# A change to a kernel

A Trainium2 kernel in raw Bass. Each change is traced through the code before it is run; then its result is given, and at the end why.

## The inputs

From the reference program:

~~~python
kernel_name = 'mk_xattn_ffn_d1_seqx_r4_f78b94'
~~~

The reference program's inputs, by name, type and shape:

~~~text
x: float32 [4, 512, 256]
ctx_1024: float32 [4, 1024, 256]
mask_BxS2_ik0: int32 [4, 1024]
L0_xattn_w_q: float32 [256, 256]
L0_xattn_w_k: float32 [256, 256]
L0_xattn_w_v: float32 [256, 256]
L0_xattn_w_o: float32 [256, 256]
L0_ffn_ln1_weight: float32 [256]
L0_ffn_ln1_bias: float32 [256]
L0_ffn_ln2_weight: float32 [256]
L0_ffn_ln2_bias: float32 [256]
L0_ffn_qkv_weight: float32 [384, 256]
L0_ffn_proj_weight: float32 [256, 256]
L0_ffn_router_weight: float32 [8, 256]
L0_ffn_moe_w1: float32 [8, 256, 512]
L0_ffn_moe_w2: float32 [8, 512, 256]
~~~

## The kernel

This version passes the check below. Parts that the changes do not touch are left out, as marked.

~~~python
import numpy as np
import concourse.bass as bass
from concourse import mybir
from contextlib import ExitStack
F32 = mybir.dt.float32
F32R = mybir.dt.float32r
BF16 = mybir.dt.bfloat16
I32 = mybir.dt.int32
ALU = mybir.AluOpType
ACT = mybir.ActivationFunctionType
AX = mybir.AxisListType
P = 128
B, SQ, SK, D = 4, 512, 1024, 256
H, DK = 16, 16
KC = D // P
QT, KT = SQ // P, SK // P
NT = B * QT
EPS = 1e-5
MASKED = -10000.0
HH = H // 2
UNITS = 2 * B
CD = D // HH
QUADS = 2 * UNITS
GROUPS = QUADS * KT
PIECE_RUNS = ((0, 3), (1, 2), (2, 1))
R_MASK = sum(n for _, n in PIECE_RUNS) * DK
R_MAX = R_MASK + 2
R_ALL = R_MAX + 3
MASK_PARTS = (-39936.0, -64.0)
assert sum(MASK_PARTS) == MASKED * DK ** 0.5
def attention_jobs():
    def proj(b):
        jobs = [("xT", b)] + [("q", b, j) for j in range(QT)] + [("trq", b)]
        for g in range(2):
            jobs += [("kv", b, g * 4 + j) for j in range(4)] + [("trk", b, g)]
        return jobs
    def maxes(quad):
        return [("max", quad, h, qt) for h in range(4) for qt in range(QT)] + [("mxt", quad)]
    cost = {"xT": 1.5, "q": .85, "kv": 1.4, "trq": 2., "trk": 2., "max": 1.13, "mxt": 2.}
    before = proj(0) + maxes(0)
    places = [[] for _ in range(GROUPS)]
    for b in range(B):
        work = maxes(4 * b + 1)
        if b + 1 < B:
            coming = proj(b + 1)[1:]
            second = maxes(4 * b + 2)
            work += second[:4] + coming[:10] + second[4:] + coming[10:] + maxes(4 * b + 3) + maxes(4 * b + 4)
        else:
            work += maxes(4 * b + 2) + maxes(4 * b + 3)
        first = max(32 * b - LEAD, 0)
        last = 32 * b + 32 - LEAD if b + 1 < B else GROUPS - 8 - LEAD
        total, spent = sum(cost[j[0]] for j in work), 0.0
        for j in work:
            places[first + int(spent / total * (last - first))].append(j)
            spent += cost[j[0]]
    for quad in range(QUADS - 1):
        places[8 * quad + 9].append(("out", quad))
    for b in range(B - 1):
        places[32 * b + 3].insert(0, ("xT", b + 1))
        places[32 * b + 33].append(("oT", b))
        places[32 * b + 34].insert(0, ("oP", b))
    after = [("out", QUADS - 1), ("oT", B - 1), ("oP", B - 1)]
    jobs = before + [j for now in places for j in now] + after
    index = {j: n for n, j in enumerate(jobs)}
    for b in range(B - 1):
        assert index[("oT", b)] < index[("oP", b)] < index.get(("xT", b + 2), len(jobs))
        assert index[("xT", b + 1)] < index[("q", b + 1, 0)] and index[("xT", b + 1)] < index[("out", 4 * b)]
    return index, before, places, after
LEAD = 4
def cross_attention(nc, ctx, io, xt, wide, narrow, values):
    index, before, places, after = attention_jobs()
    jobs = sorted(index, key=index.get)
    def sb(name, shape, dt):
        return ctx.enter_context(nc.sbuf_tensor(name, shape, dt))
    def sem(name):
        return ctx.enter_context(nc.semaphore(name))
# ... lines 77 to 81 left out
    mcol_i = sb("mcol_i", [P, B * KT], I32)
    mcol = sb("mcol", [P, B * KT], F32)
    kcos = sb("kcos", [P, 2, KT, CD], F32)
    ksin = sb("ksin", [P, 2, KT, CD], F32)
    mcoef = sb("mcoef", [2 * B, 1], F32)
    mrow = sb("mrow", [2 * B, SK], BF16)
# ... lines 88 to 99 left out
    pieces = sb("pieces", [P, 2, 3, KC, 512], BF16)
    rest = sb("rest", [P, KC, 512], F32)
# ... lines 102 to 106 left out
    NP = 7
    probs = sb("probs", [P, NP, SQ], F32)
    wraw = {w: probs[:, n, :].rearrange("p (k d) -> p k d", k=KC) for n, w in enumerate("qkvo")}
    mrow_i = probs[0:2 * B, 4:6, :].rearrange("r a n -> r (a n)").bitcast(I32)
# ... lines 111 to 116 left out
    q_dram = nc.dram_tensor("q_pieces", [B, 3, KC, P, SQ], BF16, kind="Internal").ap()
    m_dram = nc.dram_tensor("m_pieces", [QUADS, 4, 3, SQ], BF16, kind="Internal").ap()
    k_dram = nc.dram_tensor("k_pieces", [B, 3, KC, P, SK], BF16, kind="Internal").ap()
    x_in = [sem(f"x_in{b}") for b in range(B)]
    w_in, tab_in, c_in = sem("w_in"), sem("tab_in"), sem("c_in")
    ones_set, ones_in = sem("ones_set"), sem("ones_in")
    stack_in = [sem(f"stack_in{i}") for i in range(3)]
    maxrow_in, maxrow_out = [sem(f"maxrow_in{i}") for i in range(2)], sem("maxrow_out")
    pieces_out = [sem(f"pieces_out{i}") for i in range(2)]
    w_split, c_high, c_split, mask_set = sem("w_split"), sem("c_high"), sem("c_split"), sem("mask_set")
    var_set, std_set, xn_set, values_prepared = sem("var_set"), sem("std_set"), sem("xn_set"), sem("values_prepared")
    dve_step = sem("dve_step")
    pe_done, dve_done, act_done, pool_done = sem("pe_done"), sem("dve_done"), sem("act_done"), sem("pool_done")
    score_ready, exp_done, pv_done, outT_set = sem("score_ready"), sem("exp_done"), sem("pv_done"), sem("outT_set")
    STACK = 16 * (2 * len(PIECE_RUNS) + 1)
    SPLIT = ("xT", "trq", "trk", "mxt", "oT")
    ACT_KINDS = SPLIT + ("kv",)
    POOL_KINDS = ("q", "kv", "trq", "trk")
    PIECED = ("trq", "trk")
    def act_count(n):
        return sum(j[0] in ACT_KINDS for j in jobs[:n + 1])
    def pool_count(n):
        return sum(j[0] in POOL_KINDS for j in jobs[:n + 1])
    def last_before(n, kinds):
        return max((m for m in range(n) if jobs[m][0] in kinds), default=-1)
    high_context = {("trk", b, 1): 2 * b + 2 for b in range(B - 1)}
    high_context |= {("mxt", max(4 * b - 1, 0)): 2 * b + 3 for b in range(B - 1)}
    def tile_number(j):
        return j[1] * (QT + KT) + (j[2] if j[0] == "q" else QT + j[2])
    def transposed_by(tile):
        b, r = divmod(tile, QT + KT)
        return index[("trq", b) if r < QT else ("trk", b, (r - QT) // 4)]
    def piece_job(j):
        return 3 * j[1] + (0 if j[0] == "trq" else 1 + j[2])
    def pieces_stored(last, i):
        return sum(t % 2 == i for t in range(last + 1))
    block = ctx.enter_context(nc.Block())
    @block.sync
    def _(sp):
        def load_x(b):
            sp.dma_start(xt[:, QT * b:QT * b + QT, :],
                         io["x"][SQ * b:SQ * b + SQ, :].rearrange("(t p) d -> p t d", p=P)).then_inc(x_in[b], 16)
        def load_context(i):
            if i > 0:
                sp.wait_ge(c_split, i)
            sp.dma_start(craw[:, :, :], io["ctxT"][:, 512 * i:512 * i + 512].rearrange("(k p) t -> p k t", p=P)).then_inc(c_in, 16)
        def load_stack(u):
            b, c = divmod(u, 2)
            if u >= 3:
                sp.wait_ge(score_ready, 64 * (u - 2))
            row = 0
            for piece, n in PIECE_RUNS:
                rows = slice(row, row + DK * n)
                sp.dma_start(qst[u % 3][rows, :, :].rearrange("r h t -> r (h t)"),
                             q_dram[b, piece, c].rearrange("(d h) t -> d (h t)", h=HH)
                             .unsqueeze(0).to_broadcast([n, DK, HH * SQ])).then_inc(stack_in[u % 3], 16)
                sp.dma_start(kst[u % 3][rows, :, :].rearrange("r h t -> r (h t)"),
                             k_dram[b, 0:n, c].rearrange("a (d h) t -> a d (h t)", h=HH)).then_inc(stack_in[u % 3], 16)
                row += DK * n
            sp.dma_start(kst[u % 3][R_MASK:R_MAX, :, :],
                         mrow[2 * b:2 * b + 2, :].unsqueeze(1).to_broadcast([2, HH, SK])).then_inc(stack_in[u % 3], 16)
        def load_max_rows(quad):
            u, h = quad // 2, 4 * (quad % 2)
            sp.wait_ge(dve_done, index[("mxt", quad)] + 1)
            sp.dma_start(m_dram[quad], mxp[:, :, :]).then_inc(maxrow_out, 16)
            sp.wait_ge(maxrow_out, 16 * (quad + 1))
            if quad >= 2:
                sp.wait_ge(score_ready, 32 * (quad - 2) + 1)
            sp.dma_start(qst[u % 3][R_MAX:R_ALL, h:h + 4, :], m_dram[quad].rearrange("h a t -> a h t")).then_inc(maxrow_in[quad % 2], 16)
        def store_pieces(j):
            sp.wait_ge(pool_done, pool_count(index[j]))
            dst = q_dram[j[1]] if j[0] == "trq" else k_dram[j[1]][:, :, :, 512 * j[2]:512 * j[2] + 512]
            sp.dma_start(dst.rearrange("a c p t -> p (a c) t"),
                         pieces[:, piece_job(j) % 2, :, :, :].rearrange("p a c t -> p (a c) t")).then_inc(pieces_out[piece_job(j) % 2], 16)
        def stacks(b):
            store_pieces(("trq", b))
            store_pieces(("trk", b, 0))
            store_pieces(("trk", b, 1))
            for i in range(2):
                sp.wait_ge(pieces_out[i], 16 * pieces_stored(3 * b + 2, i))
            load_stack(2 * b)
            load_stack(2 * b + 1)
        load_x(0)
        load_context(0)
        for dst, name in ((ident[:, :], "ident"), (mcol_i[:, :], "mask_col"), (mrow_i, "mask_row"), (mcoef[:, :], "mask_coef")):
            sp.dma_start(dst, io[name]).then_inc(tab_in, 16)
        sp.dma_start(cos[:, :, :], io["cos"]).then_inc(tab_in, 16)
        sp.dma_start(sin[:, :, :], io["sin"]).then_inc(tab_in, 16)
        for b in range(1, B):
            load_x(b)
        load_context(1)
        load_context(2)
        sp.wait_ge(ones_in, 6 * 16)
        sp.wait_ge(mask_set, 1)
        stacks(0)
        load_max_rows(0)
        load_context(3)
        for b in range(B):
            load_max_rows(4 * b + 1)
            load_max_rows(4 * b + 2)
            if b + 1 < B:
                stacks(b + 1)
                if b + 2 < B:
                    load_context(2 * b + 4)
                load_max_rows(4 * b + 3)
                if b + 2 < B:
                    load_context(2 * b + 5)
                load_max_rows(4 * b + 4)
        load_max_rows(QUADS - 1)
    @block.gpsimd
    def _(pool):
        nc.gpsimd.memset(ones[:, :], 1.0).then_inc(ones_set, 1)
        for i in range(3):
            for st, n in ((qst[i], HH), (kst[i], 2 * HH)):
                pool.wait_ge(ones_set, 1)
                pool.dma_start(st[R_MASK:R_ALL, :, :].rearrange("r h (a n) -> r (h a) n", n=512),
                               ones[0:R_ALL - R_MASK, :].unsqueeze(1).to_broadcast([R_ALL - R_MASK, n, 512])).then_inc(ones_in, 16)
        def split_context(i):
            part = slice(512 * (i % 2), 512 * (i % 2) + 512)
            pool.wait_ge(c_high, i + 1)
            nc.gpsimd.tensor_tensor(c_lo[:, :, part], craw[:, :, :], c_hi[:, :, part].bitcast(F32), ALU.subtract).then_inc(c_split, 1)
        split_context(0)
        split_context(1)
        for i in range(2):
            nc.gpsimd.memset(vaug[i][:, :, :, DK:DK + 1], 1.0).then_inc(values_prepared, 1)
        def job(j):
            n, kind = index[j], j[0]
            if kind not in POOL_KINDS:
                if j in high_context:
                    split_context(high_context[j])
                return
            pool.wait_ge(dve_done, n + 1)
            if kind in ("q", "kv"):
                r = tile_number(j)
                nc.gpsimd.tensor_tensor(roped[:, r % 8, :], roped[:, r % 8, :], rope_b[:, r % 2, :], ALU.add).then_inc(pool_done, 1)
                return
            i = piece_job(j) % 2
            nc.gpsimd.tensor_tensor(pieces[:, i, 2, :, :], rest[:, :, :], pieces[:, i, 1, :, :], ALU.subtract).then_inc(pool_done, 1)
            if j in high_context:
                split_context(high_context[j])
        for j in jobs:
            job(j)
    @block.scalar
    def _(act):
        for w in "qkvo":
            act.dma_start(wraw[w], io["w" + w].rearrange("(k p) n -> p k n", p=P)).then_inc(w_in, 16)
        for i, tiles in enumerate((slice(0, QT), slice(QT, NT))):
            act.wait_ge(var_set, i + 1)
            nc.scalar.activation(std[:, tiles], varc[:, tiles], ACT.Sqrt).then_inc(std_set, 1)
        def job(j):
            n, kind = index[j], j[0]
            if kind not in ACT_KINDS:
                return
            act.wait_ge(pe_done, n + 1)
            src = wide[n % 2]
            if kind == "kv":
                b, kt = j[1:]
                if kt == 0:
                    if b < 2:
                        act.wait_ge(values_prepared, 3)
                    else:
                        act.wait_ge(pv_done, 32 * (b - 1))
                nc.scalar.activation(vaug[b % 2][:, kt, :, 0:DK],
                                     src[:, 1, 0:D].rearrange("p (h d) -> p h d", h=H), ACT.Copy).then_inc(act_done, 1)
                return
            if kind in ("xT", "oT"):
                m = last_before(n, ("q", "oP"))
                if m >= 0:
                    act.wait_ge(pe_done, m + 1)
                dst, src = xT_hi[:, :, :], src[:, :, :]
            elif kind in ("trq", "trk"):
                if piece_job(j) >= 2:
                    act.wait_ge(pieces_out[piece_job(j) % 2], 16 * (piece_job(j) // 2))
                dst, src = pieces[:, piece_job(j) % 2, 0, :, :], src[:, :, :]
            else:
                if j[1] > 0:
                    act.wait_ge(maxrow_out, 16 * j[1])
                dst, src = mxp[:, 0, :], src[0:4, 0, :]
            nc.scalar.activation(dst, src, ACT.Copy).then_inc(act_done, 1)
        def exponential(g, hq):
            n = 4 * g + hq
            act.wait_ge(score_ready, n + 1)
            if n >= NP:
                act.wait_ge(pv_done, (n - NP) // 4 + 1)
            nc.scalar.activation(probs[:, n % NP, :], narrow[n % 3][:, :], ACT.Exp, scale=DK ** -0.5).then_inc(exp_done, 1)
        def take_out(quad):
            act.wait_ge(pv_done, 8 * (quad + 1))
            if quad >= 1:
                act.wait_ge(pe_done, index[("out", quad - 1)] + 1)
            nc.scalar.activation(outT[:, :], values[:, :], ACT.Copy).then_inc(outT_set, 1)
        for j in before:
            job(j)
        for g in range(GROUPS):
            now = places[g]
            exponential(g, 0)
            exponential(g, 1)
            for j in now[0:1]:
                job(j)
            exponential(g, 2)
# ... lines 316 to 326 left out
    def _(dve):
        steps = [0]
        def step(ins):
            steps[0] += 1
            ins.then_inc(dve_step, 1)
        def settle():
            dve.wait_ge(dve_step, steps[0])
        nc.vector.memset(values[:, :], 0.0).then_inc(values_prepared, 1)
        def statistics(batches):
            for b in batches:
                dve.wait_ge(x_in[b], 16)
                for t in range(QT * b, QT * b + QT):
                    step(nc.vector.bn_stats(stats[:, t, :], xt[:, t, :]))
            settle()
            tiles = slice(QT * batches[0], QT * batches[-1] + QT)
            for t in range(tiles.start, tiles.stop):
                step(nc.vector.bn_aggr(mv[:, t, :], stats[:, t, :]))
            settle()
            nc.vector.tensor_scalar_add(varc[:, tiles], mv[:, tiles, 1], EPS).then_inc(var_set, 1)
        def deviations(i, tiles):
            dve.wait_ge(std_set, i + 1)
            step(nc.vector.reciprocal(rstd[:, tiles], std[:, tiles]))
            settle()
        def split_weight(w):
            step(nc.vector.tensor_copy(w_hi[w][:, :, :], wraw[w]))
            settle()
            nc.vector.tensor_tensor(w_lo[w][:, :, :], wraw[w], w_hi[w][:, :, :].bitcast(F32), ALU.subtract).then_inc(w_split, 1)
        def key_tables(b):
            for out, table in ((kcos, cos), (ksin, sin)):
                step(nc.vector.tensor_tensor(out[:, b % 2, :, :], table[:, :, :],
                                             mcol[:, KT * b:KT * b + KT].unsqueeze(2).to_broadcast([P, KT, CD]), ALU.mult))
        def normalise(b):
            for t in range(QT):
                nc.vector.tensor_scalar(xn[:, t, :], xt[:, QT * b + t, :], mv[:, QT * b + t, 0:1],
                                        rstd[:, QT * b + t:QT * b + t + 1], ALU.subtract, ALU.mult).then_inc(xn_set, 1)
        def high_part(i):
            b, g = divmod(i, 2)
            dve.wait_ge(c_in, 16 * (i + 1))
            if b > 0:
                dve.wait_ge(pe_done, index[("kv", b - 1, 4 * g + 3)] + 1)
            nc.vector.tensor_copy(c_hi[:, :, 512 * g:512 * g + 512], craw[:, :, :]).then_inc(c_high, 1)
        statistics([0])
        dve.wait_ge(w_in, 64)
        split_weight("q")
        deviations(0, slice(0, QT))
        normalise(0)
        high_part(0)
        split_weight("k")
        split_weight("v")
        statistics(list(range(1, B)))
        dve.wait_ge(tab_in, 96)
        step(nc.vector.tensor_scalar(mcol[:, :], mcol_i[:, :], 0.0, None, ALU.not_equal))
        nc.vector.tensor_scalar(mrow[:, :], mrow_i, 0.0, mcoef[:, 0:1], ALU.is_equal, ALU.mult).then_inc(mask_set, 1)
        high_part(1)
        settle()
        key_tables(0)
        split_weight("o")
        deviations(1, slice(QT, NT))
        def job(j):
            n, kind = index[j], j[0]
            slot = wide[n % 2]
            dve.wait_ge(pe_done, n + 1)
            if kind in SPLIT:
                dve.wait_ge(act_done, act_count(n))
            if kind in PIECED or kind == "mxt":
                m = last_before(n, PIECED)
                if m >= 0:
                    dve.wait_ge(pool_done, pool_count(m))
            if kind in ("xT", "oT"):
                nc.vector.tensor_tensor(xT_lo[:, :, :], slot[:, :, :], xT_hi[:, :, :].bitcast(F32), ALU.subtract).then_inc(dve_done, 1)
                if kind == "xT" and j[1] + 1 < B:
                    key_tables(j[1] + 1)
                if j == ("xT", 0):
                    normalise(1)
                elif kind == "oT" and j[1] + 2 < B:
                    normalise(j[1] + 2)
            elif kind in ("q", "kv"):
                r = tile_number(j)
                if r >= 2:
                    before_last = [m for m in range(n) if jobs[m][0] in ("q", "kv")][-2]
                    dve.wait_ge(pool_done, pool_count(before_last))
                    if r >= 8:
                        dve.wait_ge(pe_done, transposed_by(r - 8) + 1)
# ... lines 410 to 420 left out
                nc.vector.tensor_tensor(rot, swapped, s.rearrange("p (i two) -> p i two", two=2)
                                        .unsqueeze(3).to_broadcast([P, CD // 2, 2, HH]), ALU.mult).then_inc(dve_done, 1)
            elif kind in ("trq", "trk"):
                part = pieces[:, piece_job(j) % 2, :, :, :]
                step(nc.vector.tensor_tensor(rest[:, :, :], slot[:, :, :], part[:, 0, :, :], ALU.subtract))
                settle()
                nc.vector.tensor_copy(part[:, 1, :, :], rest[:, :, :]).then_inc(dve_done, 1)
            elif kind == "mxt":
                left = rest[0:4, 0, :]
# ... lines 430 to 432 left out
                settle()
                nc.vector.tensor_tensor(mxp[:, 2, :], left, mxp[:, 1, :], ALU.subtract).then_inc(dve_done, 1)
            elif kind == "max":
                quad, h, qt = j[1:]
                if quad >= 2 and h == 0 and qt == 0:
                    dve.wait_ge(pe_done, index[("mxt", quad - 2)] + 1)
                nc.vector.tensor_reduce(mx[quad % 2][:, 4 * qt + h:4 * qt + h + 1], slot[:, :, :], axis=AX.XY, op=ALU.max,
                                        negate=True).then_inc(dve_done, 1)
            elif kind == "out":
                b, first = j[1] // 4, 64 * (j[1] % 4)
                if b > 0 and first == 0:
                    dve.wait_ge(pe_done, index[("oT", b - 1)] + 1)
                if j[1] > 0:
                    dve.wait_ge(dve_done, index[("out", j[1] - 1)] + 1)
                o = slot[:, 0, :].rearrange("p (q h e) -> p q h e", q=QT, e=32)
                step(nc.vector.reciprocal(rec[:, :].rearrange("p (q h e) -> p q h e", q=QT, e=1), o[:, :, :, DK:DK + 1]))
                settle()
                nc.vector.tensor_tensor(attn[:, :, first:first + 64].rearrange("p q (h d) -> p q h d", d=DK), o[:, :, :, 0:DK],
                                        rec[:, :].rearrange("p (q h e) -> p q h e", q=QT, e=1).to_broadcast([P, QT, 4, DK]),
                                        ALU.mult).then_inc(dve_done, 1)
            elif kind == "oP":
                b = j[1]
                xb = xt[:, QT * b:QT * b + QT, :]
                nc.vector.tensor_tensor(xb, slot[:, :, :].rearrange("p k (t d) -> p (k t) d", d=D), xb, ALU.add).then_inc(dve_done, 1)
        for j in jobs:
            job(j)
            if j in high_context:
                high_part(high_context[j])
    @block.tensor
    def _(pe):
        pe.wait_ge(tab_in, 96)
        pe.wait_ge(values_prepared, 3)
        def project(out, hi, lo, t, w, cols=slice(0, D)):
            for i, (a, c) in enumerate(((hi, w_hi[w]), (hi, w_lo[w]), (lo, w_hi[w]))):
                for k in range(KC):
                    last = nc.tensor.matmul(out, a[:, k, P * t:P * t + P], c[:, k, cols],
                                            start=(i, k) == (0, 0), stop=(i, k) == (2, KC - 1))
            return last
        def job(j):
            n, kind = index[j], j[0]
            slot = wide[n % 2]
            if n >= 2:
                pe.wait_ge(dve_done, n - 1)
                if jobs[n - 2][0] == "kv":
                    pe.wait_ge(act_done, act_count(n - 2))
            if kind == "xT":
                pe.wait_ge(xn_set, QT * (j[1] + 1))
                for k in range(KC):
                    for t in range(QT):
                        last = nc.tensor.transpose(slot[:, k, P * t:P * t + P], xn[:, t, P * k:P * k + P], ident[:, :])
            elif kind == "q":
                if j[2] == 0:
                    m = index[("xT", j[1])]
                    pe.wait_ge(dve_done, m + 1)
                    pe.wait_ge(w_split, 1)
                last = project(slot[:, 0, 0:D], xT_hi, xT_lo, j[2], "q")
            elif kind == "kv":
                if j[2] == 0:
                    pe.wait_ge(c_split, j[1] + 1)
                    pe.wait_ge(w_split, 3)
                project(slot[:, 0, 0:D], c_hi, c_lo, j[2], "k")
                last = project(slot[:, 1, 0:D], c_hi, c_lo, j[2], "v")
            elif kind in ("trq", "trk"):
                b = j[1]
                first = (QT + KT) * b + (0 if kind == "trq" else QT + 4 * j[2])
                pe.wait_ge(pool_done, pool_count(last_before(n, ("q", "kv"))))
                for k in range(KC):
                    for t in range(4):
                        last = nc.tensor.transpose(slot[:, k, P * t:P * t + P], roped[:, (first + t) % 8, P * k:P * k + P], ident[:, :])
            elif kind == "max":
                quad, h, qt = j[1:]
                u, h = quad // 2, 4 * (quad % 2) + h
                if h == 0 and qt == 0:
                    pe.wait_ge(stack_in[u % 3], STACK * (u // 3 + 1))
                for k in range(2):
                    last = nc.tensor.matmul(slot[:, k, :], qst[u % 3][0:R_MAX, h, P * qt:P * qt + P],
                                            kst[u % 3][0:R_MAX, h, 512 * k:512 * k + 512], start=True, stop=True)
            elif kind == "mxt":
                pe.wait_ge(dve_done, n)
                for qt in range(QT):
                    last = nc.tensor.transpose(slot[0:4, 0, P * qt:P * qt + P], mx[j[1] % 2][:, 4 * qt:4 * qt + 4], ident[:, :])
            elif kind == "out":
                pe.wait_ge(outT_set, j[1] + 1)
                for qt in range(QT):
                    last = nc.tensor.transpose(slot[:, 0, P * qt:P * qt + P], outT[:, P * qt:P * qt + P], ident[:, :])
            elif kind == "oT":
                pe.wait_ge(dve_done, index[("out", 4 * j[1] + 3)] + 1)
                for k in range(KC):
                    for t in range(QT):
                        last = nc.tensor.transpose(slot[:, k, P * t:P * t + P], attn[:, t, P * k:P * k + P], ident[:, :])
            elif kind == "oP":
                pe.wait_ge(dve_done, index[("oT", j[1])] + 1)
                pe.wait_ge(w_split, 4)
                for t in range(QT):
                    last = project(slot[:, t // 2, D * (t % 2):D * (t % 2) + D], aT_hi, aT_lo, t, "o")
            last.then_inc(pe_done, 1)
        def score(g, hq):
            u, quad, kt = g // 16, g // 8, g % 8
            n, h = 4 * g + hq, 4 * (quad % 2) + hq
            if kt == 0 and hq == 0:
                pe.wait_ge(maxrow_in[quad % 2], 16 * (quad // 2 + 1))
            if n >= 3:
                pe.wait_ge(exp_done, n - 2)
            nc.tensor.matmul(narrow[n % 3][:, :], kst[u % 3][0:R_ALL, h, P * kt:P * kt + P],
                             qst[u % 3][0:R_ALL, h, :], start=True, stop=True).then_inc(score_ready, 1)
        def weigh(g):
            b, kt = g // 32, g % 8
            pe.wait_ge(exp_done, 4 * g + 4)
            if g % 32 == 0:
                pe.wait_ge(act_done, act_count(index[("kv", b, KT - 1)]))
            if kt == 0 and g > 0:
                pe.wait_ge(outT_set, g // 8)
            for hq in range(4):
                h = 4 * (g // 8 % 4) + hq
                last = nc.tensor.matmul(values[32 * hq:32 * hq + DK + 1, :], vaug[b % 2][:, kt, h, :], probs[:, (4 * g + hq) % NP, :],
                                        start=kt == 0, stop=kt == KT - 1)
            last.then_inc(pv_done, 1)
# ... lines 550 to 568 left out
E_, F, EH = 8, 512, 4
FC = F // P
REP = H // EH
QKV = D + 2 * EH * DK
LEAST = -3.4028234663852886e38
def expert_weights(nc, ctx, io):
    def sb(name, shape, dt):
        return ctx.enter_context(nc.sbuf_tensor(name, shape, dt))
    class Weights:
# ... lines 578 to 582 left out
        arrived = ctx.enter_context(nc.semaphore("expert_arrived"))
        split = ctx.enter_context(nc.semaphore("expert_split"))
        step = ctx.enter_context(nc.semaphore("expert_step"))
    return Weights
def load_expert(sp, nc, W, io, e):
    if e > 0:
        sp.wait_ge(W.split, e)
    sp.dma_start(W.raw1[:, :, :], io["w1"][e].rearrange("(k p) f -> p k f", p=P)).then_inc(W.arrived, 16)
    sp.dma_start(W.raw2[:, :, :], io["w2"][e].rearrange("(k p) d -> p k d", p=P)).then_inc(W.arrived, 16)
def split_expert(pool, nc, W, e):
    i = e % 2
    pool.wait_ge(W.arrived, 32 * (e + 1))
    nc.gpsimd.tensor_copy(W.w1_hi[i][:, :, :], W.raw1[:, :, :]).then_inc(W.step, 1)
    nc.gpsimd.tensor_copy(W.w2_hi[i][:, :, :], W.raw2[:, :, :]).then_inc(W.step, 1)
    pool.wait_ge(W.step, 2 * (e + 1))
    nc.gpsimd.tensor_tensor(W.w1_lo[i][:, :, :], W.raw1[:, :, :], W.w1_hi[i][:, :, :].bitcast(F32), ALU.subtract)
    nc.gpsimd.tensor_tensor(W.w2_lo[i][:, :, :], W.raw2[:, :, :], W.w2_hi[i][:, :, :].bitcast(F32), ALU.subtract).then_inc(W.split, 1)
def attention_and_router(nc, ctx, io, xt, y2_hi, y2_lo, gates, W, wide, narrow, values):
    def sb(name, shape, dt):
        return ctx.enter_context(nc.sbuf_tensor(name, shape, dt))
    def sem(name):
        return ctx.enter_context(nc.semaphore(name))
# ... lines 605 to 627 left out
    which = sb("which", [P, NT, 8], mybir.dt.uint32)
# ... lines 629 to 638 left out
    def turn_full(turn):
        return 2 * min(turn + 1, 4) + max(0, min(turn + 1 - 4, 4)) + 2 * max(0, turn + 1 - 8)
# ... lines 641 to 644 left out
    def _(sp):
        sp.dma_start(ident[:, :], io["ident"]).then_inc(const_in, 16)
        sp.dma_start(lncol[:, :, :], io["lncol"]).then_inc(const_in, 16)
        sp.dma_start(iota[:, :], io["iota"]).then_inc(const_in, 16)
        for n, (name, raw, _, _) in enumerate(weights):
            if n > 0:
                sp.wait_ge(w_split, n)
            sp.dma_start(raw, io[name].rearrange("(k p) n -> p k n", p=P)).then_inc(wraw_in, 16)
        for e in range(2):
            load_expert(sp, nc, W, io, e)
    @block.gpsimd
    def _(pool):
        for e in range(2):
            split_expert(pool, nc, W, e)
        pool.wait_ge(x2_set, 1)
        nc.gpsimd.tensor_tensor(xt[:, :, :], xt[:, :, :], h0[:, :, :], ALU.add).then_inc(residual_set, 1)
    @block.scalar
    def _(act):
        def roots(k):
            act.wait_ge(var_set, k + 1)
            nc.scalar.activation(std[:, :], varc[:, :], ACT.Sqrt).then_inc(std_set, 1)
        def apply_affine(turn):
            which_norm = 0 if turn < 4 else 1
            act.wait_ge(transposed, turn + 1)
            if turn > 0:
                act.wait_ge(parts_set, turn)
            for k in range(KC):
                nc.scalar.activation(full[:, k, :], wide[turn % 2][:, k, :], ACT.Identity,
                                     scale=lncol[:, 2 * which_norm, k:k + 1], bias=lncol[:, 2 * which_norm + 1, k:k + 1]).then_inc(full_set, 1)
        roots(0)
        roots(1)
        act.wait_ge(const_in, 48)
        for s in range(B):
            apply_affine(s)
            for t in range(QT):
                i = QT * s + t
                act.wait_ge(product_ready, i + 1)
                nc.scalar.activation(qkv[:, i, :], narrow[i % 3][:, 0:QKV], ACT.Copy).then_inc(qkv_copied, 1)
        act.wait_ge(scores_set, 1)
        nc.scalar.activation(sc[:, :, :, :], sc[:, :, :, :], ACT.Exp, scale=DK ** -0.5).then_inc(exps_set, 1)
        for s in range(B):
            act.wait_ge(transposed, 4 + s + 1)
            if s > 0:
                act.wait_ge(product_ready, NT + QT * s)
            nc.scalar.activation(yT_hi[:, :, :], wide[s % 2][:, :, :], ACT.Copy).then_inc(full_set, 1)
        roots(2)
        for s in range(B):
            apply_affine(8 + s)
        act.wait_ge(shifted, 1)
        nc.scalar.activation(logits[:, :, :], logits[:, :, :], ACT.Exp).then_inc(gate_exps, 1)
    @block.vector
    def _(dve):
        steps = [0]
        def step(ins):
            steps[0] += 1
            ins.then_inc(dve_step, 1)
        def settle():
            dve.wait_ge(dve_step, steps[0])
        def statistics(k, src):
            for t in range(NT):
                step(nc.vector.bn_stats(stats[:, t, :], src[:, t, :]))
            settle()
            for t in range(NT):
                step(nc.vector.bn_aggr(mv[:, t, :], stats[:, t, :]))
            settle()
            nc.vector.tensor_scalar_add(varc[:, :], mv[:, :, 1], EPS).then_inc(var_set, 1)
            dve.wait_ge(std_set, k + 1)
            step(nc.vector.reciprocal(rstd[:, :], std[:, :]))
            settle()
        def normalise(dst, src, t):
            return nc.vector.tensor_scalar(dst, src, mv[:, t, 0:1], rstd[:, t:t + 1], ALU.subtract, ALU.mult)
        def normalise_turn(turn):
            if turn >= 10 or turn in (2, 3):
                dve.wait_ge(transposed, turn - 1)
            for t in range(QT):
                i = QT * (turn % 4) + t
                last = normalise(norm[:, turn % 2, t, :], h0[:, i, :], i)
            last.then_inc(norm_set, 1)
        def split_turn(turn, hi, lo):
            if turn < 8 and turn % 4 > 0:
                dve.wait_ge(product_ready, NT * (turn // 4) + QT * (turn % 4))
            dve.wait_ge(full_set, turn_full(turn))
            step(nc.vector.tensor_copy(hi, full[:, :, :]))
            settle()
            nc.vector.tensor_tensor(lo, full[:, :, :], hi.bitcast(F32), ALU.subtract).then_inc(parts_set, 1)
# ... lines 730 to 746 left out
        def head_dims(i, a):
            return qkv[:, i, a:a + D].rearrange("p (g r d) -> p g r d", g=EH, r=REP)
        def shared(i, a):
            return qkv[:, i, a:a + EH * DK].rearrange("p (g r d) -> p g r d", g=EH, r=1).to_broadcast([P, EH, REP, DK])
# ... lines 751 to 765 left out
        step(nc.vector.tensor_reduce(topv, by_head, axis=AX.X, op=ALU.max))
# ... lines 767 to 769 left out
        step(nc.vector.tensor_reduce(denv, by_head, axis=AX.X, op=ALU.add))
# ... lines 771 to 807 left out
        def per_tile(a):
            return a.unsqueeze(2).to_broadcast([P, NT, E_])
# ... lines 810 to 836 left out
    def _(pe):
        pe.wait_ge(const_in, 48)
        def transposes(turn, src):
            if turn >= 2:
                pe.wait_ge(parts_set, turn - 1)
            for k in range(KC):
                for t in range(QT):
                    last = nc.tensor.transpose(wide[turn % 2][:, k, P * t:P * t + P], src(t)[:, P * k:P * k + P], ident[:, :])
            last.then_inc(transposed, 1)
        def products(out, hi, lo, t, w_hi, w_lo):
            for i, (a, c) in enumerate(((hi, w_hi), (hi, w_lo), (lo, w_hi))):
                for k in range(KC):
                    last = nc.tensor.matmul(out, a[:, k, P * t:P * t + P], c[:, k, :], start=(i, k) == (0, 0), stop=(i, k) == (2, KC - 1))
            return last
        def first_turn(s):
            pe.wait_ge(norm_set, s + 1)
            transposes(s, lambda t: norm[:, s % 2, t, :])
        first_turn(0)
        for s in range(B):
            if s + 1 < B:
                first_turn(s + 1)
            pe.wait_ge(parts_set, s + 1)
            pe.wait_ge(w_split, 1)
            for t in range(QT):
                i = QT * s + t
                if i >= 3:
                    pe.wait_ge(qkv_copied, i - 2)
                products(narrow[i % 3][:, 0:QKV], yT_hi, yT_lo, t, qkvw_hi, qkvw_lo).then_inc(product_ready, 1)
        pe.wait_ge(ao_set, 1)
        pe.wait_ge(w_split, 2)
        transposes(4, lambda t: ao[:, t, :])
        for s in range(B):
            if s + 1 < B:
                transposes(4 + s + 1, lambda t: ao[:, QT * (s + 1) + t, :])
            pe.wait_ge(parts_set, 4 + s + 1)
            for t in range(QT):
                i = QT * s + t
                if i >= 3:
                    pe.wait_ge(added, i - 2)
                products(narrow[(NT + i) % 3][:, 0:D], yT_hi, yT_lo, t, projw_hi, projw_lo).then_inc(product_ready, 1)
        def last_turn(s):
            pe.wait_ge(norm_set, 4 + s + 1)
            transposes(8 + s, lambda t: norm[:, s % 2, t, :])
        last_turn(0)
        pe.wait_ge(w_split, 3)
        for s in range(B):
            if s + 1 < B:
                last_turn(s + 1)
            pe.wait_ge(parts_set, 8 + s + 1)
            for t in range(QT):
                i = QT * s + t
                last = products(values[:, E_ * i:E_ * i + E_], y2_hi, y2_lo, i, rw_hi, rw_lo)
        last.then_inc(logits_ready, 1)
def experts(nc, ctx, io, xt, y2_hi, y2_lo, gates, W, wide, narrow, values, out):
    def sb(name, shape, dt):
        return ctx.enter_context(nc.sbuf_tensor(name, shape, dt))
    def sem(name):
        return ctx.enter_context(nc.semaphore(name))
    CH = 512
    NCH = NT * P // CH
    TC = CH // P
# ... lines 898 to 907 left out
    def _(sp):
        for e in range(2, E_):
            load_expert(sp, nc, W, io, e)
        for c in range(NCH):
            sp.wait_ge(summed, TC * (chunks - NCH + c + 1))
            sp.dma_start(out[CH * c:CH * c + CH, :].rearrange("(t p) d -> p t d", p=P), xt[:, TC * c:TC * c + TC, :]).then_inc(stored, 16)
        sp.wait_ge(stored, 16 * NCH)
    @block.gpsimd
    def _(pool):
        for e in range(2, E_):
            pool.wait_ge(down_ready, TC * NCH * (e - 1))
            split_expert(pool, nc, W, e)
    @block.scalar
    def _(act):
        for m in range(chunks):
            for f in range(FC):
                act.wait_ge(up_ready, FC * m + f + 1)
                if m >= 2:
                    act.wait_ge(parts_set, FC * (m - 2) + f + 1)
                nc.scalar.activation(hid[m % 2][:, f, :], up_banks[f], ACT.Gelu_apprx_tanh).then_inc(gelu_done, 1)
    @block.vector
    def _(dve):
        def split(m):
            i = m % 2
            if m >= 2:
                dve.wait_ge(down_ready, TC * (m - 1))
            for f in range(FC):
                dve.wait_ge(gelu_done, FC * m + f + 1)
                nc.vector.tensor_copy(hid_hi[i][:, f, :], hid[i][:, f, :]).then_inc(hi_set, 1)
            for f in range(FC):
                dve.wait_ge(hi_set, FC * m + f + 1)
                nc.vector.tensor_tensor(hid_lo[i][:, f, :], hid[i][:, f, :], hid_hi[i][:, f, :].bitcast(F32), ALU.subtract).then_inc(parts_set, 1)
        split(0)
        for m in range(chunks):
            if m + 1 < chunks:
                split(m + 1)
            e, c = divmod(m, NCH)
            for j in range(TC):
                t = TC * c + j
                dve.wait_ge(down_ready, TC * m + j + 1)
                if e > 0:
                    dve.wait_ge(summed, TC * (m - NCH) + j + 1)
                nc.vector.scalar_tensor_tensor(out=xt[:, t, :], in0=down_banks[j][:, 0:D], scalar=gates[:, t, e:e + 1],
                                               in1=xt[:, t, :], op0=ALU.mult, op1=ALU.add).then_inc(summed, 1)
    @block.tensor
    def _(pe):
        def up(m):
            e, c = divmod(m, NCH)
            if c == 0:
                pe.wait_ge(W.split, e + 1)
            cols = slice(CH * c, CH * c + CH)
            for f in range(FC):
                rows = slice(P * f, P * f + P)
                if m >= 1:
                    pe.wait_ge(gelu_done, FC * (m - 1) + f + 1)
                for i, (w, y) in enumerate(((W.w1_hi, y2_hi), (W.w1_hi, y2_lo), (W.w1_lo, y2_hi))):
                    for k in range(KC):
                        last = nc.tensor.matmul(up_banks[f], w[e % 2][:, k, rows], y[:, k, cols], start=(i, k) == (0, 0), stop=(i, k) == (2, KC - 1))
                last.then_inc(up_ready, 1)
        def down(m):
            e, i = m // NCH, m % 2
            pe.wait_ge(parts_set, FC * (m + 1))
            for j in range(TC):
                toks = slice(P * j, P * j + P)
                if m >= 1:
                    pe.wait_ge(summed, TC * (m - 1) + j + 1)
                n = 0
                for h, w in ((hid_hi, W.w2_hi), (hid_hi, W.w2_lo), (hid_lo, W.w2_hi)):
                    for f in range(FC):
                        last = nc.tensor.matmul(down_banks[j][:, 0:D], h[i][:, f, toks], w[e % 2][:, f, :], start=n == 0, stop=n == 3 * FC - 1)
                        n += 1
                last.then_inc(down_ready, 1)
        up(0)
        for m in range(chunks):
            if m + 1 < chunks:
                up(m + 1)
            down(m)
def tables():
    inv = 1.0 / np.float32(10000.0) ** (np.arange(0, DK, 2, dtype=np.float32) / DK)
    ang = np.repeat(np.arange(SK, dtype=np.float32)[:, None] * inv.astype(np.float32)[None, :], 2, axis=-1)
    sign = np.where(np.arange(DK) % 2 == 0, -1.0, 1.0).astype(np.float32)
    c, s = (np.tile(v, (1, CD // DK)).reshape(KT, P, CD).transpose(1, 0, 2) for v in (np.cos(ang), np.sin(ang) * sign))
    return {"cos": np.ascontiguousarray(c), "sin": np.ascontiguousarray(s), "ident": np.eye(P, dtype=np.float32),
            "iota": np.tile(np.arange(E_, dtype=np.float32), (P, 1)),
            "mask_coef": np.tile(np.array(MASK_PARTS, np.float32), B)[:, None]}
def program(nc, io, out):
    with ExitStack() as ctx:
        xt = ctx.enter_context(nc.sbuf_tensor("xt", [P, NT, D], F32))
        wide = [ctx.enter_context(nc.psum_tensor(f"wide{i}", [P, 2, 512], F32)) for i in range(2)]
        narrow = [ctx.enter_context(nc.psum_tensor(f"narrow{i}", [P, 512], F32)) for i in range(3)]
        values = ctx.enter_context(nc.psum_tensor("values", [P, 512], F32))
        with ExitStack() as part:
            cross_attention(nc, part, io, xt, wide, narrow, values)
        y2_hi = ctx.enter_context(nc.sbuf_tensor("y2_hi", [P, KC, NT * P], F32R))
        y2_lo = ctx.enter_context(nc.sbuf_tensor("y2_lo", [P, KC, NT * P], F32R))
        gates = ctx.enter_context(nc.sbuf_tensor("gates", [P, NT, E_], F32))
        W = expert_weights(nc, ctx, io)
# ... lines 1005 to 1008 left out
def kernel(**inputs):
# ... lines 1010 to 1012 left out
    T = np.ascontiguousarray
# ... lines 1014 to 1030 left out
    io = {n: nc.dram_tensor("in_" + n, v.shape, mybir.dt.from_np(v.dtype), kind="ExternalInput").ap() for n, v in arrays.items()}
    out = nc.dram_tensor("out", (B * SQ, D), F32, kind="ExternalOutput").ap()
# ... lines 1033 to 1036 left out
~~~

## The check

Each version is built for the chip and then run in the instruction-level simulator with its race detector on. The run must end, and the outputs must be finite and agree with the reference within bounds. A version can fail by a data race, a semaphore race, a deadlock, NaN or inf, wrong values, a read of memory that it has not written, or a refusal by the build. The simulator fills memory that was never written with NaN and refuses most reads of bytes that still belong to an earlier tile.

## Change 1, to the kernel above

~~~diff
--- before.py
+++ after.py
@@ -36,17 +36,23 @@
         return jobs
     def maxes(quad):
         return [("max", quad, h, qt) for h in range(4) for qt in range(QT)] + [("mxt", quad)]
+    def interleave(many, few):
+        out, n = [], 0
+        for i, j in enumerate(many):
+            out.append(j)
+            while n < len(few) and (n + 1) * len(many) <= (i + 1) * len(few):
+                out.append(few[n])
+                n += 1
+        return out + few[n:]
     cost = {"xT": 1.5, "q": .85, "kv": 1.4, "trq": 2., "trk": 2., "max": 1.13, "mxt": 2.}
-    before = proj(0) + maxes(0)
+    before = proj(0) + proj(1)[:EARLY] + maxes(0)
     places = [[] for _ in range(GROUPS)]
     for b in range(B):
-        work = maxes(4 * b + 1)
-        if b + 1 < B:
-            coming = proj(b + 1)[1:]
-            second = maxes(4 * b + 2)
-            work += second[:4] + coming[:10] + second[4:] + coming[10:] + maxes(4 * b + 3) + maxes(4 * b + 4)
-        else:
-            work += maxes(4 * b + 2) + maxes(4 * b + 3)
+        work = sum((maxes(4 * b + i) for i in range(1, 5 if b + 1 < B else 4)), [])
+        if b == 0:
+            work = work[:17] + interleave(work[17:34], proj(1)[EARLY:]) + work[34:]
+        elif b + 1 < B:
+            work = work[:23] + interleave(work[23:40], proj(b + 1)[1:]) + work[40:]
         first = max(32 * b - LEAD, 0)
         last = 32 * b + 32 - LEAD if b + 1 < B else GROUPS - 8 - LEAD
         total, spent = sum(cost[j[0]] for j in work), 0.0
@@ -54,18 +60,21 @@
             places[first + int(spent / total * (last - first))].append(j)
             spent += cost[j[0]]
     for quad in range(QUADS - 1):
-        places[8 * quad + 9].append(("out", quad))
+        places[8 * quad + 9].insert(1, ("out", quad))
     for b in range(B - 1):
-        places[32 * b + 3].insert(0, ("xT", b + 1))
-        places[32 * b + 33].append(("oT", b))
-        places[32 * b + 34].insert(0, ("oP", b))
+        if b > 0:
+            places[32 * b + 4].insert(1, ("xT", b + 1))
+        places[32 * b + 34].insert(1, ("oT", b))
+        places[32 * b + 35].insert(1, ("oP", b))
     after = [("out", QUADS - 1), ("oT", B - 1), ("oP", B - 1)]
     jobs = before + [j for now in places for j in now] + after
     index = {j: n for n, j in enumerate(jobs)}
     for b in range(B - 1):
         assert index[("oT", b)] < index[("oP", b)] < index.get(("xT", b + 2), len(jobs))
-        assert index[("xT", b + 1)] < index[("q", b + 1, 0)] and index[("xT", b + 1)] < index[("out", 4 * b)]
+        assert index.get(("oP", b - 1), -1) < index[("xT", b + 1)] < index[("q", b + 1, 0)]
+        assert index[("xT", b + 1)] < index[("out", 4 * b)]
     return index, before, places, after
+EARLY = 11
 LEAD = 4
 def cross_attention(nc, ctx, io, xt, wide, narrow, values):
     index, before, places, after = attention_jobs()
@@ -139,8 +148,9 @@
         return sum(j[0] in POOL_KINDS for j in jobs[:n + 1])
     def last_before(n, kinds):
         return max((m for m in range(n) if jobs[m][0] in kinds), default=-1)
-    high_context = {("trk", b, 1): 2 * b + 2 for b in range(B - 1)}
-    high_context |= {("mxt", max(4 * b - 1, 0)): 2 * b + 3 for b in range(B - 1)}
+    high_context = {("kv", 0, 0): 1, ("trk", 0, 0): 2, ("trk", 0, 1): 3, ("mxt", 1): 4, ("mxt", 2): 5, ("trk", 2, 1): 6, ("mxt", 8): 7}
+    assert sorted(high_context, key=index.get) == list(high_context) and len(high_context) == 2 * B - 1
+    assert all(index[j] < index[("kv", i // 2, 4 * (i % 2))] for j, i in high_context.items())
     def tile_number(j):
         return j[1] * (QT + KT) + (j[2] if j[0] == "q" else QT + j[2])
     def transposed_by(tile):
@@ -188,14 +198,9 @@
             dst = q_dram[j[1]] if j[0] == "trq" else k_dram[j[1]][:, :, :, 512 * j[2]:512 * j[2] + 512]
             sp.dma_start(dst.rearrange("a c p t -> p (a c) t"),
                          pieces[:, piece_job(j) % 2, :, :, :].rearrange("p a c t -> p (a c) t")).then_inc(pieces_out[piece_job(j) % 2], 16)
-        def stacks(b):
-            store_pieces(("trq", b))
-            store_pieces(("trk", b, 0))
-            store_pieces(("trk", b, 1))
+        def batch_stored(b):
             for i in range(2):
                 sp.wait_ge(pieces_out[i], 16 * pieces_stored(3 * b + 2, i))
-            load_stack(2 * b)
-            load_stack(2 * b + 1)
         load_x(0)
         load_context(0)
         for dst, name in ((ident[:, :], "ident"), (mcol_i[:, :], "mask_col"), (mrow_i, "mask_row"), (mcoef[:, :], "mask_coef")):
@@ -208,19 +213,38 @@
         load_context(2)
         sp.wait_ge(ones_in, 6 * 16)
         sp.wait_ge(mask_set, 1)
-        stacks(0)
+        store_pieces(("trq", 0))
+        store_pieces(("trk", 0, 0))
+        load_context(3)
+        store_pieces(("trk", 0, 1))
+        batch_stored(0)
+        load_stack(0)
+        load_stack(1)
+        store_pieces(("trq", 1))
+        store_pieces(("trk", 1, 0))
+        load_context(4)
         load_max_rows(0)
-        load_context(3)
         for b in range(B):
             load_max_rows(4 * b + 1)
+            if b == 0:
+                load_context(5)
             load_max_rows(4 * b + 2)
+            if b == 0:
+                store_pieces(("trk", 1, 1))
+                load_context(6)
+                batch_stored(1)
+                load_stack(2)
+            elif b + 1 < B:
+                store_pieces(("trq", b + 1))
+                store_pieces(("trk", b + 1, 0))
+                store_pieces(("trk", b + 1, 1))
+                batch_stored(b + 1)
+                load_stack(2 * b + 2)
+                if b == 1:
+                    load_context(7)
+            load_max_rows(4 * b + 3)
             if b + 1 < B:
-                stacks(b + 1)
-                if b + 2 < B:
-                    load_context(2 * b + 4)
-                load_max_rows(4 * b + 3)
-                if b + 2 < B:
-                    load_context(2 * b + 5)
+                load_stack(2 * b + 3)
                 load_max_rows(4 * b + 4)
         load_max_rows(QUADS - 1)
     @block.gpsimd
@@ -235,10 +259,9 @@
             part = slice(512 * (i % 2), 512 * (i % 2) + 512)
             pool.wait_ge(c_high, i + 1)
             nc.gpsimd.tensor_tensor(c_lo[:, :, part], craw[:, :, :], c_hi[:, :, part].bitcast(F32), ALU.subtract).then_inc(c_split, 1)
-        split_context(0)
-        split_context(1)
         for i in range(2):
             nc.gpsimd.memset(vaug[i][:, :, :, DK:DK + 1], 1.0).then_inc(values_prepared, 1)
+        split_context(0)
         def job(j):
             n, kind = index[j], j[0]
             if kind not in POOL_KINDS:
@@ -249,9 +272,9 @@
             if kind in ("q", "kv"):
                 r = tile_number(j)
                 nc.gpsimd.tensor_tensor(roped[:, r % 8, :], roped[:, r % 8, :], rope_b[:, r % 2, :], ALU.add).then_inc(pool_done, 1)
-                return
-            i = piece_job(j) % 2
-            nc.gpsimd.tensor_tensor(pieces[:, i, 2, :, :], rest[:, :, :], pieces[:, i, 1, :, :], ALU.subtract).then_inc(pool_done, 1)
+            else:
+                i = piece_job(j) % 2
+                nc.gpsimd.tensor_tensor(pieces[:, i, 2, :, :], rest[:, :, :], pieces[:, i, 1, :, :], ALU.subtract).then_inc(pool_done, 1)
             if j in high_context:
                 split_context(high_context[j])
         for j in jobs:
@@ -260,9 +283,10 @@
     def _(act):
         for w in "qkvo":
             act.dma_start(wraw[w], io["w" + w].rearrange("(k p) n -> p k n", p=P)).then_inc(w_in, 16)
-        for i, tiles in enumerate((slice(0, QT), slice(QT, NT))):
+        def deviation(i, tiles):
             act.wait_ge(var_set, i + 1)
             nc.scalar.activation(std[:, tiles], varc[:, tiles], ACT.Sqrt).then_inc(std_set, 1)
+        deviation(0, slice(0, QT))
         def job(j):
             n, kind = index[j], j[0]
             if kind not in ACT_KINDS:
@@ -306,6 +330,8 @@
             nc.scalar.activation(outT[:, :], values[:, :], ACT.Copy).then_inc(outT_set, 1)
         for j in before:
             job(j)
+            if j == ("kv", 0, 4):
+                deviation(1, slice(QT, NT))
         for g in range(GROUPS):
             now = places[g]
             exponential(g, 0)
@@ -365,23 +391,18 @@
             if b > 0:
                 dve.wait_ge(pe_done, index[("kv", b - 1, 4 * g + 3)] + 1)
             nc.vector.tensor_copy(c_hi[:, :, 512 * g:512 * g + 512], craw[:, :, :]).then_inc(c_high, 1)
+        def masks():
+            dve.wait_ge(tab_in, 96)
+            step(nc.vector.tensor_scalar(mcol[:, :], mcol_i[:, :], 0.0, None, ALU.not_equal))
+            nc.vector.tensor_scalar(mrow[:, :], mrow_i, 0.0, mcoef[:, 0:1], ALU.is_equal, ALU.mult).then_inc(mask_set, 1)
+            settle()
+            key_tables(0)
         statistics([0])
         dve.wait_ge(w_in, 64)
         split_weight("q")
         deviations(0, slice(0, QT))
         normalise(0)
         high_part(0)
-        split_weight("k")
-        split_weight("v")
-        statistics(list(range(1, B)))
-        dve.wait_ge(tab_in, 96)
-        step(nc.vector.tensor_scalar(mcol[:, :], mcol_i[:, :], 0.0, None, ALU.not_equal))
-        nc.vector.tensor_scalar(mrow[:, :], mrow_i, 0.0, mcoef[:, 0:1], ALU.is_equal, ALU.mult).then_inc(mask_set, 1)
-        high_part(1)
-        settle()
-        key_tables(0)
-        split_weight("o")
-        deviations(1, slice(QT, NT))
         def job(j):
             n, kind = index[j], j[0]
             slot = wide[n % 2]
@@ -392,13 +413,14 @@
                 m = last_before(n, PIECED)
                 if m >= 0:
                     dve.wait_ge(pool_done, pool_count(m))
+                m = last_before(n, ("mxt",))
+                if m >= 0:
+                    dve.wait_ge(dve_done, m + 1)
             if kind in ("xT", "oT"):
                 nc.vector.tensor_tensor(xT_lo[:, :, :], slot[:, :, :], xT_hi[:, :, :].bitcast(F32), ALU.subtract).then_inc(dve_done, 1)
-                if kind == "xT" and j[1] + 1 < B:
+                if kind == "xT" and 0 < j[1] < B - 1:
                     key_tables(j[1] + 1)
-                if j == ("xT", 0):
-                    normalise(1)
-                elif kind == "oT" and j[1] + 2 < B:
+                if kind == "oT" and j[1] + 2 < B:
                     normalise(j[1] + 2)
             elif kind in ("q", "kv"):
                 r = tile_number(j)
@@ -456,12 +478,25 @@
                 nc.vector.tensor_tensor(xb, slot[:, :, :].rearrange("p k (t d) -> p (k t) d", d=D), xb, ALU.add).then_inc(dve_done, 1)
         for j in jobs:
             job(j)
+            if j == ("xT", 0):
+                split_weight("k")
+            elif j == ("q", 0, 1):
+                split_weight("v")
+            elif j == ("q", 0, 3):
+                masks()
+            elif j == ("kv", 0, 2):
+                statistics(list(range(1, B)))
+            elif j == ("kv", 0, 5):
+                deviations(1, slice(QT, NT))
+                normalise(1)
+                key_tables(1)
+            elif j == ("kv", 1, 1):
+                split_weight("o")
             if j in high_context:
                 high_part(high_context[j])
     @block.tensor
     def _(pe):
         pe.wait_ge(tab_in, 96)
-        pe.wait_ge(values_prepared, 3)
         def project(out, hi, lo, t, w, cols=slice(0, D)):
             for i, (a, c) in enumerate(((hi, w_hi[w]), (hi, w_lo[w]), (lo, w_hi[w]))):
                 for k in range(KC):
@@ -538,6 +573,8 @@
         def weigh(g):
             b, kt = g // 32, g % 8
             pe.wait_ge(exp_done, 4 * g + 4)
+            if g == 0:
+                pe.wait_ge(values_prepared, 3)
             if g % 32 == 0:
                 pe.wait_ge(act_done, act_count(index[("kv", b, KT - 1)]))
             if kt == 0 and g > 0:
~~~

### Trace

1. The diff in order.
   - Job order: new `interleave`; `before` gains `proj(1)[:EARLY]` (11 jobs); `out`, `oT`, `oP` and `xT` move inside `places`.
   - `high_context` becomes an explicit table for chunks 1 to 7 (`craw`, `c_hi`, `c_lo`, `c_high`, `c_split`).
   - sync queue: `stacks` is unrolled; stores, `load_context`, `load_stack` and `load_max_rows` are reordered (`pieces_out`, `stack_in`, `maxrow_out`, `maxrow_in`, `m_dram`, `qst`).
   - gpsimd: `split_context(1)` moves into the jobs.
   - scalar: the second `deviation` moves after `("kv", 0, 4)`.
   - vector: set-up work moves between jobs; a `dve_done` wait is added around `rest`; `key_tables` and `normalise(1)` move.
   - tensor: the `values_prepared` wait moves to `weigh(0)`.

2. Indices. `proj(0)` takes 0 to 15: `xT` 0, `q` 1 to 4, `trq` 5, `kv` 6 to 9, `trk` 10, `kv` 11 to 14, `trk` 15. `proj(1)[:11]` takes 16 to 26, ending at `trk(1,0)`. `maxes(0)` takes 27 to 43. For b=0, five jobs go among the 17 of `maxes(2)`, after positions 4, 7, 11, 14 and 17. So `kv(1,7)` precedes `mxt(2)`, and `trk(1,1)` follows it.

3. Can a context half be overwritten early, or read before its split? `high_part(2)` runs after `trk(0,0)` and waits for `kv(0,3)`; `high_part(3)` waits for `kv(0,7)`, `high_part(5)` for `kv(1,7)`. PE's explicit wait is only `c_split, j[1] + 1`. For chunk 1, gpsimd runs `split_context(1)` after `kv(0,0)`, and PE's `trk(0,0)` waits `pool_done` through `kv(0,3)`, later on that queue, before `kv(0,4)`. Chunk 2 is covered by `trq(1)`, chunk 3 by `trk(1,0)`. Each core's share runs in order, and completion joins all cores. These close.

4. Does the sync queue block on itself early? `load_context(2)` needs `c_split` 2, made after `kv(0,0)`. `mask_set` comes after `q(0,3)`. `load_context(3)` needs `c_split` 3, made after `trk(0,0)`. ACT's `trk(0,1)` is piece job 2 and needs `pieces_out[0]` 16, from the store issued before `load_context(3)`. `trk(1,0)` is piece job 4 and needs 32, from the `trk(0,1)` store. No cycle.

5. Moved vector work. `masks()` reads `mrow_i`, which sits in `probs` slots 4 and 5, and `split_weight("o")` reads slot 3. Both run before DVE's `mxt(0)`, on which `load_max_rows(0)`, and so the first score and exponential, depend. `deviation(1)` waits `var_set` 2, from statistics after `kv(0,2)`; DVE waits `std_set` 2 after `kv(0,5)`. `normalise(1)` overwrites `xn` after DVE passed `pe_done` for `xT(0)`. Closed.

6. `rest`: `mxt` writes `rest[0:4]`; a following `trk` now waits `dve.wait_ge(dve_done, m + 1)` for that `mxt`, and `pool_done` covers gpsimd's read. Closed. The removed `values_prepared` wait reappears at `g == 0` in `weigh`, before the first write to `values`. Closed.

7. sync loop, middle trip b=1: rows 5 and 6, stores for batch 2, `load_stack(4)` waiting `score_ready` 128, context 7, row 7, `load_stack(5)` waiting 192, row 8. `trk(2,1)` falls near group 48 and `maxes(8)` near 53, later than those scores. No deadlock.

8. sync loop, last trip b=3. `load_max_rows(4 * b + 3)` now stands at the level of the `for` body; formerly it was inside `if b + 1 < B`. The calls are 13, 14, then 15. The branch with `load_stack` is skipped. After the loop the unchanged line `load_max_rows(QUADS - 1)` runs, with `QUADS` = 2 * 8 = 16: quad 15 again. Does a line make the second call harmless?

9. First call for 15: `dve_done` is awaited, `m_dram[15]` is written, `maxrow_out` reaches 16 * 16 = 256, then the DMA `m_dram[15]` → `qst[1][98:101, 4:8]` is issued, raising `maxrow_in[1]` to 128. Nothing on the sync queue waits for this last DMA.

10. Second call: its `dve_done` wait is already met. It issues a write of `m_dram[15]` while the first call's read of the same bytes may still be running. Its wait `maxrow_out, 16 * (quad + 1)` is again 256, met by the first call, so the re-read of `m_dram[15]` is issued without waiting for the second write. The `score_ready` wait, 32 * 13 + 1 = 417, was passed the first time. The Trainium skill's DMA page says two DMAs through the same engine or queue are not ordered, and that only the completion semaphore orders them. So the DRAM write/read pairs are unordered, and so are the two writes into `qst[1]` rows 98 to 100.

11. PE side: `score` for quad 15 waits `maxrow_in[1]` >= 16 * 8 = 128 once. Its matmuls read `qst[1][0:101, h]` for h 4 to 7. The second DMA takes the total to 144, which nobody awaits, so PE's reads race with that write too. The two DMAs' increments can also mix to meet 128, a semaphore race as well. The bytes are identical (`mxp` no longer changes), so values would stay right; only the ordering is broken.

12. Which comes first? `mxt(15)` ends the work placed before group 116, and quad 15's scores begin at group 120. The clash on `m_dram[15]` and `qst[1]` between the back-to-back DMAs comes before PE's wait. It is present on every schedule, since no wait separates those DMAs.

13. The left-out group loops of ACT and PE fix where `take_out` and `weigh` stand against the moved `out` jobs; they are not judged.

14. Weighing: earlier hunks close. The duplicated `load_max_rows(15)` leaves accesses to `m_dram[15]` and `qst[1]` unordered. The semaphore mixture on `maxrow_in[1]` is met later. The forecast is a data race reported near the end of the attention part.

Verdict before the run: it fails with a data race (chance of passing: 5 in 100).

### Result

The version failed with a data race.

~~~text
RaceCondition: Single-core race (core 0)
WRITE(m_pieces) without proper synchronization with prior op READ(m_pieces) that updates maxrow_in1 to 128, but this WRITE only waited on maxrow_in1 >= 112. Both are SDMA packets (numbered per (queue, engine) ring, over the whole run, in the order their producers registered them): prior is packets on HWDGE queue of SP (qSPDynamicHW) engines 0,1,2 (#117 on engine 0); current is packets on HWDGE queue of SP (qSPDynamicHW) engines 0,1,2,3 (#118 on engine 0): the two DMAs spray these bytes over their engines differently (or the simulator does not know which engine moves which byte of one of them,  [cut]
Prior Instruction I-249 :  SP DMACopy wait:S[score_ready]>=417 out=[dt.bfloat16@qst1_set+403456:[[4096, 3], [512, 4], [1, 512]]] in=[dt.bfloat16@m_pieces_set+92160:[[512, 3], [1536, 4], [1, 512]]] queue=qSPDynamicHW mode=Copy oob_is_err=True cce_op=AluOpType.bypass single_packet=False ant_dge_precooked=True  update:S[maxrow_in1]+=16
Current Instruction I-251 :  SP DMACopy wait:S[dve_done]>=356 out=[dt.bfloat16@m_pieces_set+92160:[[1536, 4], [1, 1536]]] in=[dt.bfloat16@mxp_set:[[1536, 4], [1, 1536]]] queue=qSPDynamicHW mode=Copy oob_is_err=True cce_op=AluOpType.bypass single_packet=False ant_dge_precooked=True  update:S[maxrow_out]+=16
~~~

## Trying a fix

Steps 8 to 10 found it: I-249 is quad 15's first read (417, `maxrow_in1` 128), I-251 the repeated write (`dve_done` 356) at `m_pieces` offset 92160 = 15 * 6144. Each quad must load once; the trailing call is now the surplus one.

~~~diff
--- before.py
+++ after.py
@@ -247,5 +247,4 @@
                 load_stack(2 * b + 3)
                 load_max_rows(4 * b + 4)
-        load_max_rows(QUADS - 1)
     @block.gpsimd
     def _(pool):
~~~

Calls now cover quad 0 before the loop, 1 to 12 in trips 0 to 2, and 13 to 15 in the last, each once. `maxrow_out` ends at 256 and `maxrow_in[1]` at 128, the count that `score` awaits. Contexts, stacks and stores also occur once each. The failing run had already reached quad 15, so the remaining risk is the attention tail, with the moved `out` jobs beside left-out loops, and the later unchanged parts. Chance of passing: 92 in 100.

The patched version passed the check.

The pass confirms that loading quad 15 once removes the reported race, and no further finding hid behind it in the attention tail or the later parts; the patched version was not run on a chip. The patch cures the fault. It gives up no part of the change: the deleted call was an unchanged line. No other printed load or store occurs twice. The moved hunks passed together, so none is proven alone.

## Why change 1 failed

The deciding rule is narrower than step 10 puts it. In one ring, one queue of one DMA engine, a later packet's write does come after an earlier packet's read. A DMA's packets may be spread over engines, though, and nothing is ordered across them. The reported read and write use different sets of engines, so here only a wait on the read's completion would do, as the Trainium skill's DMA page has it. Before the change the last trip skipped the call under `if b + 1 < B`, and the tail call alone loaded the quad.

A worse effect is possible on a chip: both loads raise `maxrow_in[1]`, and the DMA page says an HWDGE copy on k engines posts 16 − k at once. With k = 3, two give 26, more than the 16 still missing, so PE's wait can pass before data lands (not run).

The trace in hindsight. Step 11's "values would stay right; only the ordering is broken" is false. The mixed increments that the same step names can let PE read rows 98 to 100 of `qst[1]` before quad 15's data lands, so wrong values are possible. Step 10's rule is too wide for a write after a read, which one ring does order; the spread over engines breaks that order here, so the step's conclusion holds. Step 7 places `maxes(8)` near group 53, where it begins; its last job, `mxt(8)`, is the last job of the work for b=1, and the printed costs put it in group 59. That is still later than the scores that the step names, so its conclusion stands. Steps 8 to 10 decided the case. The trace did not count the 356 or the 112 of the message. The second fault of step 11 is absent from the patched version, where quad 15 is loaded once. Step 13 left the ACT and PE group loops unjudged; the patched version differs from the failing one by one deleted line, and its pass shows that the checker found no fault in those loops or in the moves closed in steps 3 to 7.

To carry over. When a loop body is unrolled or a call is moved out of a conditional, list the calls of the last trip together with the tail call kept after the loop. Where a DMA sequence that writes the same memory is issued twice on one HWDGE queue, the second must be ordered after the first one's completion, by a wait on that queue or through another engine, even when the bytes are equal.
